# A change to a kernel

A Trainium2 kernel in raw Bass. Each change is traced through the code before it is run; then its result is given, and at the end why.

## The inputs

The reference program's inputs, by name, type and shape:

~~~text
x: float32 [8, 128, 512]
ctx_4096: float32 [8, 128, 512]
fside_Bx32xSxS2_0: float32 [8, 32, 128, 128]
mask_BxSxS2_bk0: bool [8, 128, 128]
L0_attn_up_w: float32 [128, 512]
L0_attn_gate_w: float32 [128, 512]
L0_attn_local_point: float32 [128]
L0_attn_local_approx_output: float32 [512, 128]
L0_attn_fuse_weight: float32 [512, 128, 6]
L0_attn_discount_factor: float32 [6]
L0_attn_ffn_gate_w: float32 [1248, 512]
L0_attn_ffn_up_w: float32 [1248, 512]
L0_attn_ffn_down_w: float32 [512, 1248]
L0_xattn_Wq: float32 [512, 4096]
L0_xattn_Wk: float32 [512, 4096]
L0_xattn_Wv: float32 [512, 4096]
L0_xattn_Wo: float32 [4096, 512]
L0_ffn_W_org: float32 [512, 512]
L0_ffn_lora_down: float32 [8, 512, 64]
L0_ffn_lora_up: float32 [8, 64, 512]
L0_ffn_lora_keys: float32 [8, 128]
L0_ffn_Wq: float32 [128, 512]
L1_attn_qkv_w: float32 [12288, 512]
L1_attn_out_w: float32 [512, 4096]
L1_attn_gate_w: float32 [4096, 512]
L1_attn_norm_w: float32 [4096]
L1_xattn_Wq: float32 [512, 512]
L1_xattn_Wk: float32 [512, 128]
L1_xattn_Wv: float32 [512, 128]
L1_xattn_Wo: float32 [512, 512]
L1_ffn_weight_q3: int8 [8192, 12]
L1_ffn_weight_norm: float32 [8192, 1]
L1_ffn_bias: float32 [512]
~~~

## The kernel

This version passes the check below. Parts that the changes do not touch are left out, as marked.

~~~python
import numpy as np
import concourse.bass as bass
from concourse import mybir
from contextlib import ExitStack
FP32 = mybir.dt.float32
F32R = mybir.dt.float32r
I32 = mybir.dt.int32
U8 = mybir.dt.uint8
ACT = mybir.ActivationFunctionType
ALU = mybir.AluOpType
AX = mybir.AxisListType
P = 128
B, S, D = 8, 128, 512
T = B * S
KC = D // P
HALF = T // 2
HB = B // 2
NSLOT, PIECE = 5, 1024
TAYLOR = 7
FG = 5
FPAD = FG * 256
HG = 16
E, R = 8, 64
KVH, GQ, HD = 8, 4, 16
EPS = 1e-5
MASKED = 1e30
PJ_PER = dict(ln=B, taylor=4, ffn=FG * 8, l0x=HG * 16, l0f=8, l1a=HG * 20, l1xv=4, l1x=4 * KC, l1f=4)
PJ_ORDER = ["ln0", "taylor", "ffn", "ln1", "l0x", "ln2", "l0f", "ln3", "l1a", "ln4", "l1xv", "l1x", "l1f", "ln5"]
OU_PER = dict(taylor=B, ffn=FG * B, l0x=HG * B, l0f=2 * B, l1a=HG * B, l1x=B, l1f=B)
OU_ORDER = ["taylor", "ffn", "l0x", "l0f", "l1a", "l1x", "l1f"]
CONSTS_IN = ["identity", "local_point", "discount", "bias", "lora_keys", "lora_wq", "expert_rows", "norm_w",
             "one", "block_mask", "q3", "q3_norm"]
FFN_STEPS = [("F", 0), ("F", 1), ("O", 0), ("F", 2), ("O", 1), ("F", 3), ("O", 2), ("O", 3)]
# ... lines 34 to 38 left out
def halves(engine, groups, half):
    last = groups - 1
    half((0, 0), None)
    with engine.Fori(0, last) as i:
        half((i, 1), (i, 0))
        half((i + 1, 0), (i, 1))
    half((last, 1), (last, 0))
    half(None, (last, 1))
def pairs(engine, pair):
    pair(0, True, False)
    with engine.Fori(1, B // 2 - 1) as i:
        pair(i, False, False)
    pair(B // 2 - 1, False, True)
def starts(order, per):
    at, out = 0, {}
    for name in order:
        out[name] = at
        at += per["ln" if name[:2] == "ln" else name]
    return out
PJ = starts(PJ_ORDER, PJ_PER)
HI = starts(PJ_ORDER, {k: v if k in ("ln", "l1x", "l1f") else 2 if k == "l1xv" else 0 for k, v in PJ_PER.items()})
OU = starts(OU_ORDER, OU_PER)
SC = dict(l0x=0, l1a=HG * B, l1x=2 * HG * B)
PV = dict(l0x=0, l1a=HG * B, l1x=2 * HG * B)
TP = dict(l0x=0, l1x=HG * B)
SLOT = dict(
# ... lines 65 to 69 left out
    l1a=[3 + FG + HG, 2 + FG + HG, 2 + FG + HG, 2 + HG, 2],
# ... lines 71 to 73 left out
def build(nc, a):
    ctx = ExitStack()
    with ctx:
        def sb(name, shape, dt=FP32):
            return ctx.enter_context(nc.sbuf_tensor(name, shape, dt))
        def psum(name):
            return ctx.enter_context(nc.psum_tensor(name, [P, 512], FP32))
        def sem(name):
            return ctx.enter_context(nc.semaphore(name))
        RAW = sb("raw", [P, NSLOT, PIECE])
        WH = sb("w_hi", [P, NSLOT, PIECE], F32R)
        WL = sb("w_lo", [P, NSLOT, PIECE], F32R)
        X = sb("x", [P, B, D])
        XTH = sb("xt_hi", [P, KC, T], F32R)
        XTL = sb("xt_lo", [P, KC, T], F32R)
        with ExitStack() as shared:
            Y = shared.enter_context(nc.sbuf_tensor("y", [P, B, D], FP32))
            SQ = shared.enter_context(nc.sbuf_tensor("sumsq", [P, B, 256], FP32))
            G = shared.enter_context(nc.sbuf_tensor("gate", [P, 2, 512], FP32))
            F = shared.enter_context(nc.sbuf_tensor("silu", [P, 2, 512], FP32))
        CH = sb("ctx_hi", [P, KC, T], F32R)
        CL = sb("ctx_lo", [P, KC, T], F32R)
        NA = 3840
        with ExitStack() as shared:
            QK = shared.enter_context(nc.sbuf_tensor("queries_keys", [P, 4, 512], FP32))
            VT = shared.enter_context(nc.sbuf_tensor("values", [P, HB, 256], FP32))
            TA = shared.enter_context(nc.sbuf_tensor("probs_turned", [P, 2, 256], FP32))
        AH = sb("act_hi", [P, NA], F32R)
        AL = sb("act_lo", [P, NA], F32R)
        with ExitStack() as shared:
            FS = shared.enter_context(nc.sbuf_tensor("side", [P, 2, HB, 2, S], FP32))
        KXH = sb("keys_hi", [P, 2, 512], F32R)
        KXL = sb("keys_lo", [P, 2, 512], F32R)
        with ExitStack() as shared:
            M = shared.enter_context(nc.sbuf_tensor("mask_bias", [P, B, S], FP32))
            MI = shared.enter_context(nc.sbuf_tensor("mask_int", [P, B, S // 4], I32))
            QI = shared.enter_context(nc.sbuf_tensor("q3_int", [P, 4, 64, 3], I32))
        VP = sb("values_padded", [P, 2, PIECE], F32R)
        PR = sb("probs", [P, 2, 512])
        DT = sb("decay", [P, 256])
        IDN = sb("identity", [P, P])
        BIAS = sb("bias", [P, D])
        Q3 = sb("q3_packed", [P, 4, 16 * 3], I32)
        QN = sb("q3_norm", [P, 4, 16])
        QT = sb("q3_tmp", [P, 4, 64], I32)
        QU = sb("q3_tmp2", [P, 4, 64], I32)
        QN2 = sb("q3_norm2", [P, 64])
        ST = sb("bn_stats", [P, B, 6])
        MV = sb("bn_mean_var", [P, B, 2])
        VE = sb("var_eps", [P, B])
        SD = sb("std", [P, B])
        RS = sb("rstd", [P, B])
        LP = sb("local_point", [P, 1])
        DC = sb("discount", [P, 6])
        CE = sb("coef_exp", [P, 6])
        MX = sb("row_max", [P, 4, 4])
        NM = sb("neg_max", [P, 4, 4])
        SU = sb("row_sum", [P, 4, 2])
        SM = sb("row_sum_min", [P, 2])
        RC = sb("row_recip", [P, 8])
        KEYS = sb("lora_keys", [P, E])
        LQ = sb("lora_wq", [P, KC, P])
        SEL = sb("expert_rows", [E, KC, P])
        XM = sb("x_sum", [P, KC, B])
        XM2 = sb("x_sum_lo", [P, KC, B])
        XM3 = sb("x_sum_all", [P, KC, B])
        LQT = sb("lora_q", [P, B])
        LS = sb("lora_exp", [B, E])
        LSM = sb("lora_stats", [B, 4])
        LCO = sb("lora_coef", [B, E])
        LCT = sb("lora_coef_t", [E, B])
        LCR = sb("lora_coef_rows", [P, KC, B])
        NW = sb("norm_w", [P, 2 * HG])
        ONE = sb("one", [P, 1])
        BM = sb("block_mask", [P, GQ])
        SS = sb("mean_sq", [P, B])
        SSD = sb("mean_sq_std", [P, B])
        YR = sb("y_scale", [P, B])
# ... lines 152 to 154 left out
        pv = psum("pv")
# ... lines 156 to 163 left out
        c_in, c_hi, c_ready = [sem("c_in0"), sem("c_in1")], sem("c_hi"), sem("c_ready")
# ... lines 165 to 167 left out
        pj_full, pj_hi, pj_done = sem("pj_full"), sem("pj_hi"), sem("pj_done")
        ou_full, x_done = sem("ou_full"), sem("x_done")
        sc_full, sc_done = sem("sc_full"), sem("sc_done")
        tp_full, pt_hi, tp_done = sem("tp_full"), sem("pt_hi"), sem("tp_done")
        pv_full, ct_hi, pv_done = sem("pv_full"), sem("ct_hi"), sem("pv_done")
        ce_ready, ta_d, ta_k, ta_t, ta_hi, ta_lo = (sem(n) for n in
            ("ce_ready", "ta_d", "ta_k", "ta_t", "ta_hi", "ta_lo"))
        ff_sg, ff_hi, ff_lo = (sem(n) for n in ("ff_sg", "ff_hi", "ff_lo"))
        m_ready, fm_ready = sem("m_ready"), [sem("fm_ready0"), sem("fm_ready1")]
        sx_nm, sx_exp, sx_sm, sx_rc, sx_pn = (sem(n) for n in ("sx_nm", "sx_exp", "sx_sm", "sx_rc", "sx_pn"))
        lf_sum, lf_pe, lf_v, lf_a, lf_hi, lf_lo = (sem(n) for n in
            ("lf_sum", "lf_pe", "lf_v", "lf_a", "lf_hi", "lf_lo"))
        y_zero, la_sg, la_sq, la_sqa, la_gfhi, la_gflo = (
            sem(n) for n in ("y_zero", "la_sg", "la_sq", "la_sqa", "la_gfhi", "la_gflo"))
        la_ss, la_v, la_a, la_y = sem("la_ss"), sem("la_v"), sem("la_a"), sem("la_y")
        pads_zero, pad_ready, on_done, lx_pn = (sem(n) for n in ("pads_zero", "pad_ready", "on_done", "lx_pn"))
        kr_full, kr_hi, kr_lo, kx_ready, lx_max, lx_nm, lx_exp, lx_rc, lx_on = (sem(n) for n in
            ("kr_full", "kr_hi", "kr_lo", "kx_ready", "lx_max", "lx_nm", "lx_exp", "lx_rc", "lx_on"))
        dq, w_deq, bias_added = sem("dq"), sem("w_deq"), sem("bias_added")
        def f32(ap):
            return ap.bitcast(FP32)
        def wslot(t, s, cols):
            return t[:, s, :].rearrange("p (c n) -> p c n", n=cols)
        def wpair(t, s, cols):
            return t[:, s:s + 2, :].rearrange("p s (c n) -> p (s c) n", n=cols)
        def heads_of(which, h, j):
            return QK[:, 2 * which + h, j * S:(j + 1) * S]
        def tile_b(t):
            return t[:, 3584:3840]
        def grp(t, m):
            return t[:, m * 512:(m + 1) * 512]
        def q1(t, c):
            return t[:, c * 256:(c + 1) * 256]
# ... lines 201 to 203 left out
        SUMS = SU[:, :, :].rearrange("p a b -> p (a b)")
        PADS = [(WH[:, 4, :], WL[:, 4, :]), (VP[:, 0, :], VP[:, 1, :])]
        FSF = FS[:, :, :, :, :].rearrange("p a b h s -> p (a b h s)")
        TY = [FSF[:, n * 512:(n + 1) * 512] for n in range(4)]
        MF = M[:, :, :].rearrange("p b s -> p (b s)")
        GT = [FSF[:, 0:256], FSF[:, 256:512]]
        SQT = [FSF[:, 512:768], FSF[:, 768:1024]]
        HF = [MF[:, 0:512], MF[:, 512:1024]]
        SG = PR[:, 0, :]
        def part(t, j):
            return t[:, j // 2, (j % 2) * 256:(j % 2 + 1) * 256]
        def score(j):
            return sc[j // 2][:, (j % 2) * 256:(j % 2 + 1) * 256]
        def turned_probs(j):
            return tp[:, (j % 2) * 256:(j % 2 + 1) * 256]
        def nth(base, i, per, j):
            return i * per + (base + j), (base + j) % 2
# ... lines 221 to 223 left out
        CONSTS = [IDN[:], LP[:], DC[:], BIAS[:], KEYS[:], LQ[:], SEL[:], NW[:], ONE[:], BM[:], Q3[:], QN[:]]
        @block.sync
        def _(sp):
            def load(s, k, src):
                if not isinstance(k, int) or k > 0:
                    sp.wait_ge(w_ready[s], k)
                sp.dma_start(RAW[:, s, :], src).then_inc(w_in[s], 16)
            def load_ctx(n, c):
                if n or c >= 2:
                    sp.wait_ge(c_ready, KC * n + max(c - 1, 0))
                sp.dma_start(FSF[:, (c % 2) * T:(c % 2 + 1) * T], a["ctx_t"][c]).then_inc(c_in[c % 2], 16)
            for n in range(2):
                sp.dma_start(X[:, n * HB:(n + 1) * HB, :],
                             a["x"][n * HB:(n + 1) * HB].rearrange("b p d -> p b d")).then_inc(x_in, 16)
            for dst, name in zip(CONSTS, CONSTS_IN):
                sp.dma_start(dst, a[name]).then_inc(consts_in, 16)
            for s in range(NSLOT):
                load(s, 0, a["taylor_w"][s])
            sp.dma_start(MI[:], a["mask"]).then_inc(mask_in, 16)
            for s in range(3):
                load(s, SLOT["ffn"][s], a["ffn_w"][0, s])
            sp.wait_ge(ta_lo, 2 * TAYLOR)
            load_ctx(0, 0)
            load_ctx(0, 1)
# ... lines 248 to 251 left out
            load_ctx(0, 3)
            sp.wait_ge(c_ready, KC)
            with sp.Fori(0, HG) as i:
                for s in range(4):
                    load(s, i + SLOT["l0x"][s], a["l0x_w"][bass.ds(i, 1), s].rearrange("a p n -> (a p) n"))
                for hf in range(2):
                    sp.wait_ge(sx_nm, i * B + (hf + 1) * HB)
                    sp.dma_start(FS[:, hf].rearrange("p b h s -> p (b h s)"),
                                 a["side"][bass.ds(i, 1), hf].rearrange("a p n -> (a p) n")).then_inc(fs_in[hf], 16)
            for s in range(NSLOT):
                load(s, SLOT["l0f"][s], a["l0f_w"][s])
            load(0, SLOT["l0f_up"], a["l0f_w"][NSLOT])
            with sp.Fori(0, HG) as i:
                for s in range(NSLOT):
                    load(s, i + SLOT["l1a"][s], a["l1a_w"][bass.ds(i, 1), s].rearrange("a p n -> (a p) n"))
                sp.wait_ge(sc_done, i * B + 2 + SC["l1a"])
                sp.dma_start(DT[:], a["decay"][bass.ds(i, 1)].rearrange("a p n -> (a p) n")).then_inc(dt_in, 16)
            for s in range(NSLOT):
                load(s, SLOT["l1x"][s], a["l1x_w"][s])
            sp.wait_ge(la_gflo, HG * B)
            for c in range(KC):
                load_ctx(1, c)
            for s in range(2):
                load(2 + s, SLOT["l1x_o"][s], a["l1x_w"][NSLOT + s])
            for b in range(B):
                sp.wait_ge(x_done, OU["l1f"] + b + 1)
                sp.dma_start(a["out"][b], X[:, b, :]).then_inc(out_done, 16)
            sp.wait_ge(out_done, 16 * B)
        @block.gpsimd
        def _(pool):
            def hold(*waits):
                for s, v in waits:
                    pool.wait_ge(s, v)
                pool.sem_inc(passed, 1)
            def split(s, k, free=None):
                pool.wait_ge(w_in[s], k * 16 + 16)
                hold(*([free] if free else []))
                pool.tensor_tensor(WH[:, s, :], RAW[:, s, :], ONE[:].broadcast_to((P, PIECE)), ALU.mult).then_inc(w_hi[s], 1)
                pool.wait_ge(w_hi[s], k + 1)
                pool.tensor_tensor(WL[:, s, :], RAW[:, s, :], f32(WH[:, s, :]), ALU.subtract).then_inc(w_ready[s], 1)
            def split_ctx(n):
                for c in range(KC):
                    src = FSF[:, (c % 2) * T:(c % 2 + 1) * T]
                    pool.wait_ge(c_in[c % 2], 16 * (2 * n + c // 2 + 1))
                    pool.tensor_tensor(CH[:, c, :], src, ONE[:].broadcast_to((P, T)), ALU.mult).then_inc(c_hi, 1)
                    pool.wait_ge(c_hi, KC * n + c + 1)
                    pool.tensor_tensor(CL[:, c, :], src, f32(CH[:, c, :]), ALU.subtract).then_inc(c_ready, 1)
# ... lines 299 to 309 left out
            with pool.Fori(0, HG) as i:
                for s, ahead in enumerate((6, 4, 0)):
                    split(s, i + SLOT["l0x"][s], (pj_full, i * 16 + (PJ["l0x"] - ahead)))
                for hf in range(2):
                    pool.wait_ge(fs_in[hf], i * 16 + 16)
                    for h in range(2):
                        pool.tensor_tensor(FS[:, hf, :, h, :], FS[:, hf, :, h, :], M[:, hf * HB:(hf + 1) * HB, :],
                                           ALU.add).then_inc(fm_ready[hf], 1)
                split(3, i + SLOT["l0x"][3], (ou_full, i * B + OU["l0x"]))
            split(0, SLOT["l0f"][0], (pj_full, PJ["l0x"] + HG * 16 - 6))
# ... lines 320 to 323 left out
            split(0, SLOT["l0f_up"], (ou_full, OU["l0f"] + B))
            pool.memset(Y[:], 0.0).then_inc(y_zero, 1)
            pool.memset(SQ[:], 0.0).then_inc(y_zero, 1)
            pool.wait_ge(ou_full, OU["l0f"] + 2 * B)
            with pool.Fori(0, HG) as i:
# ... lines 329 to 344 left out
            def pair(i, first, last):
                def pad_values(bb):
                    hold((pv_full, i * 16 + (PV["l1x"] + 8 * bb - 8)))
                    for t, pad in zip((AH, AL), PADS[bb % 2]):
                        src = f32(t[:, bass.ds(i * 256 + (V1 + bb * P), P)]).rearrange("p (k w) -> p k w", w=HD)
                        pool.tensor_tensor(pad.rearrange("p (k w) -> p k w", w=P)[:, :, 0:HD], src,
                                           ONE[:].unsqueeze(2).broadcast_to((P, KVH, HD)), ALU.mult).then_inc(pad_ready, 1)
                def block_keys(n, part):
                    t, kx = ((CH, KXH), (CL, KXL))[part]
                    if part == 0:
                        hold((sc_full, i * 16 + (SC["l1x"] + 2 * n - 2)))
                    keys = f32(t[:, n % KC, bass.ds(i * 256 + n // KC * S, S)])
                    pool.tensor_tensor(kx[:, n % 2, :].rearrange("p (j s) -> p j s", j=GQ),
                                       keys.unsqueeze(1).broadcast_to((P, GQ, S)),
                                       BM[:].unsqueeze(2).broadcast_to((P, GQ, S)), ALU.mult).then_inc(kx_ready, 1)
                if first:
                    for n in range(2):
# ... lines 362 to 364 left out
                for m in range(16):
                    hold((lx_rc, i * 16 + (m + 1)))
                    p = PR[:, m % 2, :].rearrange("p (h s) -> p h s", h=GQ)
                    pool.tensor_tensor(p, p, RC[:, m % 2 * GQ:(m % 2 + 1) * GQ].unsqueeze(2).broadcast_to((P, GQ, S)),
                                       ALU.mult).then_inc(lx_pn, 1)
                    if not (last and m >= 12):
                        block_keys(m // 2 + 2, m % 2)
# ... lines 372 to 377 left out
        def _(pe):
            def mm3(out, w, x, first=True, last=True):
                (wh, wl), (xh, xl) = w, x
                pe.matmul(out, wh, xh, start=first, stop=False)
                pe.matmul(out, wh, xl, start=False, stop=False)
                return pe.matmul(out, wl, xh, start=False, stop=last)
            def pj_free(n):
                if not isinstance(n, int) or n >= 2:
                    pe.wait_ge(pj_done, n - 1)
            def ou_free(n):
                if not isinstance(n, int) or n >= 2:
                    pe.wait_ge(x_done, n - 1)
            def layer_norm(l):
                for b in range(B):
                    n = PJ[f"ln{l}"] + b
                    pe.wait_ge(ln_x, B * l + b + 1)
                    pj_free(n)
                    for c in range(KC):
                        last = pe.transpose(pj[n % 2][:, c * P:(c + 1) * P], PR[:, b % 2, c * P:(c + 1) * P], IDN[:])
                    last.then_inc(pj_full, 1)
            def project(fill, w, x, width=512):
                n, bank = fill
                pj_free(n)
                for c in range(KC):
                    last = mm3(pj[bank][:, 0:width], w(c), x(c), c == 0, c == KC - 1)
                last.then_inc(pj_full, 1)
            def both(ts, f):
                return tuple(f(t) for t in ts)
            XT, C, W, A = (XTH, XTL), (CH, CL), (WH, WL), (AH, AL)
            def wide(x, hf):
                return lambda c: both(x, lambda t: t[:, c, hf * HALF:(hf + 1) * HALF])
            def rows(x, b):
                return lambda c: both(x, lambda t: t[:, c, b * S:(b + 1) * S])
            def wcols(s, j, cols=256, width=P):
                return lambda c: both(W, lambda t: wslot(t, s, cols)[:, c, j * width:(j + 1) * width])
            def wrows(s):
                return lambda c: both(W, lambda t: wpair(t, s, 512)[:, c, :])
            def ready(s, k):
                pe.wait_ge(w_ready[s], k + 1)
# ... lines 417 to 553 left out
            def l1a_half(now, before):
                for kind, n in L1A_STEPS:
                    if kind in "FS" and now:
                        i, hf = now
                    elif kind in "VO" and before:
                        i, hf = before
                        t = i * B + (hf * HB + n)
                    else:
                        continue
                    if kind == "F" and n < 6:
                        s = (0, 1, 3)[n // 2]
                        if hf == 0 and n % 2 == 0:
                            ready(s, i + SLOT["l1a"][s])
                        project(nth(PJ["l1a"], i, 20, hf * 10 + n), wcols(s, n % 2), wide(XT, hf))
                    elif kind == "F":
                        if hf == 0 and n == 6:
                            ready(2, i + SLOT["l1a"][2])
                        project(nth(PJ["l1a"], i, 20, hf * 10 + n), rows(XT, hf * HB + n - 6), wcols(2, 0, 256, 256), 256)
                    elif kind == "S":
                        pe.wait_ge(pj_done, i * 20 + (PJ["l1a"] + hf * 10 + 4))
                        pe.wait_ge(sc_done, i * B + (SC["l1a"] + hf * HB + 2))
                        for j in range(HB):
                            for h in range(2):
                                last = pe.matmul(score(j)[:, h * S:(h + 1) * S], heads_of(1, h, j), heads_of(0, h, j),
                                                 start=True, stop=True)
                            last.then_inc(sc_full, 1)
                    elif kind == "V":
                        if n == 0:
                            pe.wait_ge(pj_done, i * 20 + (PJ["l1a"] + hf * 10 + 10))
                        pe.wait_ge(sc_done, t + (SC["l1a"] + 3))
                        pe.wait_ge(pv_done, t + (PV["l1a"] + 1))
                        for h in range(2):
                            last = pe.matmul(pv[:, h * S:(h + 1) * S], VT[:, n, h * S:(h + 1) * S],
                                             part(PR, n)[:, h * S:(h + 1) * S], start=True, stop=True)
                        last.then_inc(pv_full, 1)
                    else:
                        m, bank = nth(OU["l1a"], i, B, hf * HB + n)
                        if hf == 0 and n == 0:
                            ready(4, i + SLOT["l1a"][4])
                        pe.wait_ge(la_gflo, t + 1)
                        ou_free(m)
                        for h in range(2):
                            last = mm3(ou[bank][:], both(A, lambda t: tile_b(t)[:, h * S:(h + 1) * S]),
                                       wcols(4, 0, 512, 512)(h), h == 0, h == 1)
                        last.then_inc(ou_full, 1)
# ... lines 599 to 630 left out
            def pair(i, first, last):
                def queries(f):
                    w = lambda c: both(W, lambda t: wpair(t, 0, 512)[:, c, f % KC * P:(f % KC + 1) * P])
                    x = lambda c: both(XT, lambda t: t[:, c, bass.ds(i * 256 + f // KC * 256, 256)])
                    project(nth(PJ["l1x"], i, KC, f), w, x, 256)
                def scores(m):
                    bb, c, u = m // 8 % 2, m // 2 % 4, m % 2
                    n, bank = nth(SC["l1x"], i, 16, m)
                    if m % 16 in (0, 2, 4, 6):
                        pe.wait_ge(pj_done, i * KC + (PJ["l1x"] + m // 16 * KC + c + 1))
                    if u == 0:
                        pe.wait_ge(kx_ready, i * 16 + (2 * (m // 2) + 2))
                    pe.wait_ge(lx_exp, i * 16 + (m + 1))
                    r = slice(64 * u, 64 * u + 64)
                    mm3(sc[bank][:], both(A, lambda t: q1(t, c)[r, bb * S:(bb + 1) * S]),
                        both((KXH, KXL), lambda t: t[r, (m // 2) % 2, :])).then_inc(sc_full, 1)
                def transposes(m):
                    n, bank = nth(TP["l1x"], i, 16, m)
                    pe.wait_ge(lx_pn, i * 16 + (m + 1))
                    pe.wait_ge(tp_done, n + 2)
                    for h in range(GQ):
                        done = pe.transpose(tp[:, h * S:(h + 1) * S], PR[:, bank, h * S:(h + 1) * S], IDN[:])
                    done.then_inc(tp_full, 1)
                def values(m):
                    bb, k = m // 8, m % 8
                    out = (pv, ou[1])[bb % 2]
                    n, bank = nth(TP["l1x"], i, 16, m)
                    if k == 0:
                        pe.wait_ge(pad_ready, i * 4 + (2 * bb + 2))
                        if not (first and bb == 0):
                            pe.wait_ge(on_done, i * 2 + bb)
                    pe.wait_ge(tp_done, n + 3)
                    mm3(out[:], tuple(t[:, 112 * k:112 * k + P] for t in PADS[bb % 2]),
                        both(A, lambda t: t[:, PT1 + bank * 512:PT1 + (bank + 1) * 512]),
                        k == 0, k == 7).then_inc(pv_full, 1)
                def output(bb):
                    pe.wait_ge(on_done, i * 2 + (2 + bb))
                    pe.wait_ge(x_done, i * 2 + (OU["l1x"] + bb))
                    for c in range(KC):
                        done = mm3(ou[0][:], both(A, lambda t: t[:, ON1 + c * P:ON1 + (c + 1) * P]),
                                   wrows(2)(c), c == 0, c == KC - 1)
                    done.then_inc(ou_full, 1)
# ... lines 673 to 710 left out
        @block.scalar
        def _(act):
            def hi(fill, dst, src, scale=1.0):
                act.wait_ge(pj_full, fill[0] + 1)
                act.activation(dst, src, ACT.Copy, scale=scale).then_inc(pj_hi, 1)
            def layer_norm(l):
                act.wait_ge(ln_var, l + 1)
                act.activation(SD[:], VE[:], ACT.Sqrt).then_inc(ln_std, 1)
                for b in range(B):
                    n, bank = nth(PJ[f"ln{l}"], 0, 0, b)
                    hi((n, bank), XTH[:, :, b * S:(b + 1) * S], pj[bank][:].rearrange("p (c s) -> p c s", c=KC))
            act.sem_inc(lx_exp, 2)
            act.sem_inc(la_sq, 1)
            act.wait_ge(consts_in, 16 * len(CONSTS))
            act.activation(CE[:], DC[:], ACT.Exp, scale=-1.0).then_inc(ce_ready, 1)
            layer_norm(0)
            for hf in range(2):
                for m in range(TAYLOR):
                    if hf:
                        act.wait_ge(*((ta_used, m + 1) if m < TAYLOR - 1 else (ou_full, OU["taylor"] + HB)))
                    act.wait_ge(ta_t, hf * TAYLOR + m + 1)
                    act.activation(grp(AH, m), TY[3 * (m % 2)], ACT.Copy,
                                   scale=CE[:, m - 1:m] if m else 1.0).then_inc(ta_hi, 1)
            def ffn_half(now, before):
                for kind, f in FFN_STEPS:
# ... lines 736 to 751 left out
            def l0x_half(now, before):
                for kind, n in L0X_STEPS:
# ... lines 754 to 760 left out
                    def exps(j):
                        act.wait_ge(sx_nm, i * B + (hf * HB + j + 9))
                        for h in range(2):
                            p = part(PR, j)[:, h * S:(h + 1) * S]
                            last = act.activation(p, p, ACT.Exp, bias=NM[:, j, h:h + 1], accum_out=SU[:, j, h:h + 1])
                        last.then_inc(sx_exp, 1)
# ... lines 767 to 782 left out
                    else:
                        act.wait_ge(pv_full, t + 1)
                        act.wait_ge(ou_full, t + OU["l0x"])
                        act.activation(tile_b(AH), pv[:, 0:256], ACT.Copy).then_inc(ct_hi, 1)
            halves(act, HG, l0x_half)
            layer_norm(2)
            act.wait_ge(lf_v, 3)
            act.activation(LS[:], sc[1][0:B, 0:E], ACT.Exp, bias=LSM[:, 1:2], scale=P ** -0.5,
                           accum_out=LSM[:, 2:3]).then_inc(lf_a, 1)
            for hf in range(2):
                if hf:
                    act.wait_ge(ou_full, OU["l0f"] + B + HB)
                for e in range(KC):
                    n, bank = nth(PJ["l0f"], 0, 0, hf * 4 + e)
                    act.wait_ge(pj_done, n + 1)
                    act.activation(grp(AH, e), TY[bank], ACT.Copy).then_inc(lf_hi, 1)
            layer_norm(3)
            act.wait_ge(y_zero, 2)
            def l1a_half(now, before):
                for kind, n in L1A_STEPS:
                    if kind in "FS" and now:
                        i, hf = now
                    elif kind == "V" and before:
                        i, hf = before
                        t = i * B + (hf * HB + n)
                    else:
                        continue
                    if kind == "F":
                        m, bank = nth(PJ["l1a"], i, 20, hf * 10 + n)
                        act.wait_ge(pj_full, m + 1)
                        if n in (4, 5):
                            act.wait_ge(pv_done, i * B + (PV["l1a"] + hf * HB + 1))
                            act.activation(G[:, n - 4, :], pj[bank][:], ACT.Sigmoid).then_inc(la_sg, 1)
                        else:
                            x = n if n < 4 else n - 2
                            w = 512 if n < 4 else 256
                            act.activation(F[:, x % 2, 0:w], pj[bank][:, 0:w], ACT.Sigmoid).then_inc(la_sg, 1)
                    elif kind == "V":
                        bank = n % 2
                        act.wait_ge(pv_full, t + (PV["l1a"] + 1))
                        act.wait_ge(la_sqa, t + 1)
                        act.activation(SQT[bank], pv[:, 0:256], ACT.Square).then_inc(la_sq, 1)
                        act.wait_ge(pv_done, t + (PV["l1a"] + 2))
                        act.wait_ge(ou_full, t + OU["l1a"])
                        act.activation(tile_b(AH), GT[bank], ACT.Copy).then_inc(la_gfhi, 1)
            halves(act, HG, l1a_half)
            act.wait_ge(la_v, 1)
            act.activation(SSD[:], SS[:], ACT.Sqrt).then_inc(la_a, 1)
            layer_norm(4)
            for hf in range(2):
                if hf:
                    for f in range(2):
                        fill = nth(PJ["l1xv"], 0, 0, 2 + f)
                        hi(fill, AH[:, V1 + f * HALF:V1 + (f + 1) * HALF], pj[fill[1]][:])
                act.wait_ge(kr_full, hf + 1)
                for m, bank in enumerate(key_banks[hf]):
                    act.activation(CH[:, m, hf * HALF:(hf + 1) * HALF], bank[:], ACT.Copy).then_inc(kr_hi, 1)
            for s in range(2, 4):
                act.wait_ge(w_in[s], (SLOT["l1x_o"][s - 2] + 1) * 16)
                act.activation(WH[:, s, :], RAW[:, s, :], ACT.Copy).then_inc(w_hi[s], 1)
            def pair(i, first, last):
                def queries(f):
                    fill = nth(PJ["l1x"], i, KC, f)
                    hi(fill, q1(AH, f % KC), pj[fill[1]][:, 0:256])
                def exps(m):
                    n, bank = nth(0, i, 16, m)
                    act.wait_ge(lx_nm, n + 1)
                    for h in range(GQ):
                        at = bank * GQ + h
                        done = act.activation(PR[:, bank, h * S:(h + 1) * S], sc[bank][:, h * S:(h + 1) * S], ACT.Exp,
                                              bias=NM[:, bank, h:h + 1], scale=HD ** -0.5,
                                              accum_out=SUMS[:, at:at + 1])
                    done.then_inc(lx_exp, 1)
                def heads(bb):
                    act.wait_ge(pv_full, i * 16 + (PV["l1x"] + 8 * bb + 8))
                    act.wait_ge(ou_full, i * 2 + (OU["l1x"] + bb))
                    act.activation(AH[:, ON1:ON1 + 512], (pv, ou[1])[bb % 2][:], ACT.Copy).then_inc(lx_on, 1)
                if first:
                    for c in range(KC):
                        queries(c)
                    exps(0)
                for m in range(16):
# ... lines 865 to 871 left out
                    act.wait_ge(tp_full, n + 1)
                    act.wait_ge(pv_full, i * 16 + (PV["l1x"] + m - 1))
                    act.activation(AH[:, PT1 + bank * 512:PT1 + (bank + 1) * 512], tp[:], ACT.Copy).then_inc(pt_hi, 1)
                    if m == 1 and not first:
# ... lines 876 to 886 left out
        def _(dve):
            def lo(fill, hi_at, dst, src, hi_part, scale=None):
                dve.wait_ge(pj_hi, hi_at + 1)
                if scale is None:
                    dve.tensor_tensor(dst, src, f32(hi_part), ALU.subtract).then_inc(pj_done, 1)
                else:
                    dve.scalar_tensor_tensor(dst, src, scale, f32(hi_part), ALU.mult, ALU.subtract).then_inc(pj_done, 1)
            def add_output(n, bank, dst):
                dve.wait_ge(ou_full, n + 1)
                dve.tensor_tensor(dst, dst, ou[bank][:], ALU.add).then_inc(x_done, 1)
            def add_output_b(n, bank, b):
                add_output(n, bank, X[:, b, :])
            def add_last(n, bank, b):
                add_output(n, bank, X[:, b, :])
                dve.wait_ge(x_done, n + 1)
                dve.bn_stats(ST[:, b, :], X[:, b, :]).then_inc(ln_stat, 1)
            def layer_norm(l):
                if l == 4:
                    dve.wait_ge(la_y, B)
                elif l:
                    dve.wait_ge(x_done, OU[{1: "l0x", 2: "l0f", 3: "l1a", 5: "l1f"}[l]])
                if l in (0, 4):
                    for b in range(B):
                        dve.bn_stats(ST[:, b, :], X[:, b, :]).then_inc(ln_stat, 1)
                dve.wait_ge(ln_stat, B * (l + 1))
                for b in range(B):
                    last = dve.bn_aggr(MV[:, b, :], ST[:, b, :])
                last.then_inc(ln_aggr, 1)
                dve.wait_ge(ln_aggr, l + 1)
                dve.tensor_scalar(VE[:], MV[:, :, 1], EPS, None, ALU.add).then_inc(ln_var, 1)
                dve.wait_ge(ln_std, l + 1)
                dve.reciprocal(RS[:], SD[:]).then_inc(ln_rstd, 1)
                dve.wait_ge(ln_rstd, l + 1)
                def turned(b):
                    n, bank = nth(PJ[f"ln{l}"], 0, 0, b)
                    at = (slice(None), slice(None), slice(b * S, (b + 1) * S))
                    lo((n, bank), HI[f"ln{l}"] + b, XTL[at], pj[bank][:].rearrange("p (c s) -> p c s", c=KC), XTH[at])
                for b in range(B):
                    if b >= 2:
                        dve.wait_ge(pj_full, PJ[f"ln{l}"] + b - 1)
                    dve.tensor_scalar(PR[:, b % 2, :], X[:, b, :], MV[:, b, 0:1], RS[:, b:b + 1],
                                      ALU.subtract, ALU.mult).then_inc(ln_x, 1)
                    if b >= 2:
                        turned(b - 2)
                turned(B - 2)
                turned(B - 1)
            def dequantise():
                steps = [0]
                def step(ins):
                    steps[0] += 1
                    ins.then_inc(dq, 1)
                    dve.wait_ge(dq, steps[0])
                SHR, SHL, AND, OR = ALU.logical_shift_right, ALU.logical_shift_left, ALU.bitwise_and, ALU.bitwise_or
# ... lines 940 to 970 left out
            def taylor_outputs(hf):
                for b in range(HB):
                    dve.wait_ge(ou_full, OU["taylor"] + hf * HB + b + 1)
                    xb = X[:, hf * HB + b, :]
                    dve.tensor_tensor(xb, xb, taylor_banks[hf][b][:], ALU.add).then_inc(x_done, 1)
# ... lines 976 to 1012 left out
                def chunk_lo(i, hf, j):
                    dve.wait_ge(ff_hi, i * 4 + (2 * hf + j + 1))
                    g = 2 * hf + j
                    dve.tensor_tensor(grp(AL, g), HF[j], f32(grp(AH, g)), ALU.subtract).then_inc(ff_lo, 1)
# ... lines 1017 to 1044 left out
            def l0x_half(now, before):
                def biased_max(i, hf, j):
# ... lines 1047 to 1057 left out
                    dve.tensor_scalar(NM[:, j, 0:2], MX[:, j, 0:2], -1.0, MASKED / 10,
                                      ALU.mult, ALU.min).then_inc(sx_nm, 1)
                def normalise(i, hf, j):
                    t = i * B + (hf * HB + j)
                    dve.wait_ge(sx_exp, t + 1)
                    dve.tensor_scalar(SM[:], SU[:, j, :], 1e-30, None, ALU.max).then_inc(sx_sm, 1)
                    dve.wait_ge(sx_sm, t + 1)
                    dve.reciprocal(RC[:, 0:2], SM[:]).then_inc(sx_rc, 1)
                    dve.wait_ge(sx_rc, t + 1)
                    p = part(PR, j).rearrange("p (h s) -> p h s", h=2)
                    dve.tensor_tensor(p, p, RC[:, 0:2].unsqueeze(2).broadcast_to((P, 2, S)), ALU.mult).then_inc(sx_pn, 1)
                for kind, n in L0X_STEPS:
                    if kind in "FS" and now:
# ... lines 1071 to 1086 left out
                    elif kind == "V":
                        dve.wait_ge(ct_hi, t + 1)
                        dve.tensor_tensor(tile_b(AL), pv[:, 0:256], f32(tile_b(AH)), ALU.subtract).then_inc(pv_done, 1)
                    else:
                        m, bank = nth(OU["l0x"], i, B, hf * HB + n)
# ... lines 1092 to 1096 left out
            for dst, t in ((XM, XTH), (XM2, XTL)):
                dve.tensor_reduce(dst[:].rearrange("p c b -> p (c b)"),
                                  f32(t[:]).rearrange("p c (b s) -> p (c b) s", b=B), axis=AX.X, op=ALU.add).then_inc(lf_sum, 1)
            dve.wait_ge(lf_sum, 2)
            dve.tensor_tensor(XM3[:], XM[:], XM2[:], ALU.add).then_inc(lf_sum, 1)
            for b in range(B):
                n, bank = nth(OU["l0f"], 0, 0, b)
                add_output(n, bank, X[:, b, :])
            dve.wait_ge(lf_pe, 1)
            dve.tensor_scalar(LQT[:], sc[0][:, 0:B], 1.0 / S, None, ALU.mult).then_inc(lf_v, 1)
            dve.wait_ge(lf_pe, 2)
            dve.tensor_reduce(LSM[:, 0:1], sc[1][0:B, 0:E], axis=AX.X, op=ALU.max).then_inc(lf_v, 1)
            dve.wait_ge(lf_v, 2)
            dve.tensor_scalar(LSM[:, 1:2], LSM[:, 0:1], -P ** -0.5, None, ALU.mult).then_inc(lf_v, 1)
            dve.wait_ge(lf_a, 1)
            dve.reciprocal(LSM[:, 3:4], LSM[:, 2:3]).then_inc(lf_v, 1)
            dve.wait_ge(lf_v, 4)
            dve.tensor_scalar(LCO[:], LS[:], LSM[:, 3:4], None, ALU.mult).then_inc(lf_v, 1)
            dve.wait_ge(lf_pe, 3)
            dve.tensor_copy(LCT[:], sc[0][0:E, 0:B]).then_inc(lf_v, 1)
# ... lines 1117 to 1119 left out
            for hf in range(2):
                for e in range(KC):
                    n, bank = nth(PJ["l0f"], 0, 0, hf * 4 + e)
                    dve.wait_ge(pj_full, n + 1)
                    dve.tensor_tensor(TY[bank].rearrange("p (b s) -> p b s", b=HB),
                                      pj[bank][:].rearrange("p (b s) -> p b s", b=HB),
                                      LCR[:, e, hf * HB:(hf + 1) * HB].unsqueeze(2).broadcast_to((P, HB, S)),
                                      ALU.mult).then_inc(pj_done, 1)
                    dve.wait_ge(lf_hi, hf * 4 + e + 1)
                    dve.tensor_tensor(grp(AL, e), TY[bank], f32(grp(AH, e)), ALU.subtract).then_inc(lf_lo, 1)
# ... lines 1130 to 1132 left out
            layer_norm(3)
            dve.wait_ge(y_zero, 2)
            def l1a_half(now, before):
                def decayed(i, hf, j):
                    t = i * B + (hf * HB + j)
                    if hf == 0 and j == 0:
                        dve.wait_ge(dt_in, i * 16 + 16)
                    dve.wait_ge(sc_full, i * B + (SC["l1a"] + hf * HB + 2 * (j // 2) + 2))
                    dve.tensor_tensor(part(PR, j), score(j), DT[:], ALU.mult).then_inc(sc_done, 1)
                for kind, n in L1A_STEPS:
                    if kind in "FS" and now:
                        i, hf = now
                    elif kind in "VO" and before:
                        i, hf = before
                        t = i * B + (hf * HB + n)
                    else:
                        continue
                    if kind == "F":
                        m, bank = nth(PJ["l1a"], i, 20, hf * 10 + n)
                        dve.wait_ge(la_sg, m + (1 - PJ["l1a"]))
                        if n in (4, 5):
                            g = G[:, n - 4, :]
                            dve.tensor_scalar(g, g, NW[:, bass.ds(i * 2 + (n - 4), 1)], None, ALU.mult).then_inc(pj_done, 1)
                        else:
                            x = n if n < 4 else n - 2
                            dst = QK[:, n, :] if n < 4 else VT[:, n - 6, :]
                            w = dst.shape[1]
                            dve.tensor_tensor(dst, F[:, x % 2, 0:w], pj[bank][:, 0:w], ALU.mult).then_inc(pj_done, 1)
                        if n in (6, 7):
                            decayed(i, hf, n - 4)
                    elif kind == "S":
                        decayed(i, hf, 0)
                        decayed(i, hf, 1)
                    elif kind == "V":
                        bank, b = n % 2, hf * HB + n
                        dve.wait_ge(la_sq, t + 2)
                        dve.tensor_tensor(GT[bank].rearrange("p (h s) -> p h s", h=2),
                                          pv[:, 0:256].rearrange("p (h s) -> p h s", h=2),
                                          G[:, :, n * S:(n + 1) * S], ALU.mult).then_inc(pv_done, 1)
                        dve.tensor_tensor(SQ[:, b, :], SQ[:, b, :], SQT[bank], ALU.add).then_inc(la_sqa, 1)
                        dve.wait_ge(la_gfhi, t + 1)
                        dve.tensor_tensor(tile_b(AL), GT[bank], f32(tile_b(AH)), ALU.subtract).then_inc(la_gflo, 1)
                    else:
                        m, bank = nth(OU["l1a"], i, B, hf * HB + n)
                        add_output(m, bank, Y[:, hf * HB + n, :])
            halves(dve, HG, l1a_half)
            dve.wait_ge(la_ss, 1)
            dve.tensor_scalar(SS[:], tp[:, 0:B], 1.0 / (2 * HG * P), EPS, ALU.mult, ALU.add).then_inc(la_v, 1)
            dve.wait_ge(la_a, 1)
            dve.reciprocal(YR[:], SSD[:]).then_inc(la_v, 1)
            dve.wait_ge(la_v, 2)
            for b in range(B):
                dve.scalar_tensor_tensor(X[:, b, :], Y[:, b, :], YR[:, b:b + 1], X[:, b, :],
                                         ALU.mult, ALU.add).then_inc(la_y, 1)
            layer_norm(4)
            for hf in range(2):
# ... lines 1189 to 1205 left out
            def pair(i, first, last):
                def queries(f):
                    fill = nth(PJ["l1x"], i, KC, f)
                    lo(fill, i * KC + (HI["l1x"] + f), q1(AL, f % KC), pj[fill[1]][:, 0:256], q1(AH, f % KC))
                def row_max(m):
                    n, bank = nth(SC["l1x"], i, 16, m)
                    dve.wait_ge(sc_full, n + 1)
                    dve.tensor_reduce(MX[:, bank, :], sc[bank][:].rearrange("p (h s) -> p h s", h=GQ),
                                      axis=AX.X, op=ALU.max).then_inc(lx_max, 1)
                    dve.wait_ge(lx_max, i * 16 + (m + 1))
                    dve.tensor_scalar(NM[:, bank, :], MX[:, bank, :], -HD ** -0.5, None, ALU.mult).then_inc(lx_nm, 1)
                def row_recip(m):
                    dve.wait_ge(lx_exp, i * 16 + (m + 3))
                    at = slice(m % 2 * GQ, (m % 2 + 1) * GQ)
                    dve.reciprocal(RC[:, at], SUMS[:, at]).then_inc(lx_rc, 1)
                def turned_lo(m):
                    n, bank = nth(0, i, 16, m)
                    dve.wait_ge(pt_hi, n + 1)
                    at = slice(PT1 + bank * 512, PT1 + (bank + 1) * 512)
                    dve.tensor_tensor(AL[:, at], tp[:], f32(AH[:, at]), ALU.subtract).then_inc(tp_done, 1)
                def heads(bb):
                    dve.wait_ge(lx_on, i * 2 + (bb + 1))
                    at = slice(ON1, ON1 + 512)
                    dve.tensor_tensor(AL[:, at], (pv, ou[1])[bb % 2][:], f32(AH[:, at]), ALU.subtract).then_inc(on_done, 1)
                def add(bb):
                    n = i * 2 + (OU["l1x"] + bb)
                    rows = X[:, bass.ds(i * 2 + bb, 1), :].rearrange("p a d -> p (a d)")
                    add_output(n, 0, rows)
                    dve.wait_ge(x_done, n + 1)
                    dve.bn_stats(ST[:, bass.ds(i * 2 + bb, 1), :].rearrange("p a d -> p (a d)"), rows).then_inc(ln_stat, 1)
# ... lines 1236 to 1266 left out
            for b in range(B):
                dve.tensor_tensor(X[:, b, :], X[:, b, :], BIAS[:], ALU.add).then_inc(bias_added, 1)
            for b in range(B):
                n, bank = nth(OU["l1f"], 0, 0, b)
                dve.wait_ge(bias_added, b + 1)
                add_output(n, bank, X[:, b, :])
def arr(a):
    return np.ascontiguousarray(a)
def blocks(w):
    return w.reshape(-1, P, w.shape[-1]).transpose(1, 0, 2)
def kernel(**inputs):
# ... lines 1278 to 1289 left out
    def in_cols(w):
        return w.reshape(-1, 256, KC, P).transpose(0, 3, 2, 1).reshape(-1, P, PIECE)
    def out_rows(w):
        return w.reshape(-1, 2, P, 512).transpose(0, 2, 1, 3).reshape(-1, P, PIECE)
    def square(w):
        return blocks(w).reshape(P, 2, PIECE).transpose(1, 0, 2)
# ... lines 1296 to 1303 left out
    l1a = np.stack([in_cols(qkv[n]) for n in range(3)] + [in_cols(g[L1 + "gate_w"]), out_rows(g[L1 + "out_w"].T)], 1)
# ... lines 1305 to 1310 left out
    side = g["fside_Bx32xSxS2_0"].reshape(2, HB, HG, 2, S, S).transpose(2, 0, 4, 1, 3, 5).reshape(HG, 2, P, 1024)
# ... lines 1312 to 1331 left out
    for name, v in arrays.items():
        v = arr(v)
        sent["in_" + name] = v
        aps[name] = nc.dram_tensor("in_" + name, v.shape, mybir.dt.from_np(v.dtype), kind="ExternalInput").ap()
    aps["out"] = nc.dram_tensor("out_x", (B, S, D), FP32, kind="ExternalOutput").ap()
# ... lines 1337 to 1340 left out
~~~

## The check

Each version is built for the chip and then run in the instruction-level simulator with its race detector on. The run must end, and the outputs must be finite and agree with the reference within bounds. A version can fail by a data race, a semaphore race, a deadlock, NaN or inf, wrong values, a read of memory that it has not written, or a refusal by the build. The simulator fills memory that was never written with NaN and refuses most reads of bytes that still belong to an earlier tile.

## Change 1, to the kernel above

~~~diff
--- before.py
+++ after.py
@@ -177,8 +177,8 @@
         sx_nm, sx_exp, sx_sm, sx_rc, sx_pn = (sem(n) for n in ("sx_nm", "sx_exp", "sx_sm", "sx_rc", "sx_pn"))
         lf_sum, lf_pe, lf_v, lf_a, lf_hi, lf_lo = (sem(n) for n in
             ("lf_sum", "lf_pe", "lf_v", "lf_a", "lf_hi", "lf_lo"))
-        y_zero, la_sg, la_sq, la_sqa, la_gfhi, la_gflo = (
-            sem(n) for n in ("y_zero", "la_sg", "la_sq", "la_sqa", "la_gfhi", "la_gflo"))
+        y_zero, la_sg, la_gt, la_sqa, la_gfhi, la_gflo = (
+            sem(n) for n in ("y_zero", "la_sg", "la_gt", "la_sqa", "la_gfhi", "la_gflo"))
         la_ss, la_v, la_a, la_y = sem("la_ss"), sem("la_v"), sem("la_a"), sem("la_y")
         pads_zero, pad_ready, on_done, lx_pn = (sem(n) for n in ("pads_zero", "pad_ready", "on_done", "lx_pn"))
         kr_full, kr_hi, kr_lo, kx_ready, lx_max, lx_nm, lx_exp, lx_rc, lx_on = (sem(n) for n in
@@ -269,6 +269,7 @@
             for s in range(NSLOT):
                 load(s, SLOT["l1x"][s], a["l1x_w"][s])
             sp.wait_ge(la_gflo, HG * B)
+            sp.wait_ge(la_sqa, HG * B + 2)
             for c in range(KC):
                 load_ctx(1, c)
             for s in range(2):
@@ -720,7 +721,6 @@
                     n, bank = nth(PJ[f"ln{l}"], 0, 0, b)
                     hi((n, bank), XTH[:, :, b * S:(b + 1) * S], pj[bank][:].rearrange("p (c s) -> p c s", c=KC))
             act.sem_inc(lx_exp, 2)
-            act.sem_inc(la_sq, 1)
             act.wait_ge(consts_in, 16 * len(CONSTS))
             act.activation(CE[:], DC[:], ACT.Exp, scale=-1.0).then_inc(ce_ready, 1)
             layer_norm(0)
@@ -798,6 +798,7 @@
                     act.activation(grp(AH, e), TY[bank], ACT.Copy).then_inc(lf_hi, 1)
             layer_norm(3)
             act.wait_ge(y_zero, 2)
+            act.wait_ge(pv_done, PV["l1a"] + 1)
             def l1a_half(now, before):
                 for kind, n in L1A_STEPS:
                     if kind in "FS" and now:
@@ -811,7 +812,8 @@
                         m, bank = nth(PJ["l1a"], i, 20, hf * 10 + n)
                         act.wait_ge(pj_full, m + 1)
                         if n in (4, 5):
-                            act.wait_ge(pv_done, i * B + (PV["l1a"] + hf * HB + 1))
+                            if not isinstance(i, int) or i or hf:
+                                act.wait_ge(la_gt, i * B + hf * HB)
                             act.activation(G[:, n - 4, :], pj[bank][:], ACT.Sigmoid).then_inc(la_sg, 1)
                         else:
                             x = n if n < 4 else n - 2
@@ -819,12 +821,11 @@
                             act.activation(F[:, x % 2, 0:w], pj[bank][:, 0:w], ACT.Sigmoid).then_inc(la_sg, 1)
                     elif kind == "V":
                         bank = n % 2
-                        act.wait_ge(pv_full, t + (PV["l1a"] + 1))
-                        act.wait_ge(la_sqa, t + 1)
-                        act.activation(SQT[bank], pv[:, 0:256], ACT.Square).then_inc(la_sq, 1)
-                        act.wait_ge(pv_done, t + (PV["l1a"] + 2))
+                        act.wait_ge(la_gt, t + 1)
                         act.wait_ge(ou_full, t + OU["l1a"])
                         act.activation(tile_b(AH), GT[bank], ACT.Copy).then_inc(la_gfhi, 1)
+                        act.wait_ge(la_sqa, t + 1)
+                        act.activation(SQT[bank], pv[:, 0:256], ACT.Square).then_inc(pv_done, 1)
             halves(act, HG, l1a_half)
             act.wait_ge(la_v, 1)
             act.activation(SSD[:], SS[:], ACT.Sqrt).then_inc(la_a, 1)
@@ -1165,13 +1166,14 @@
                         decayed(i, hf, 1)
                     elif kind == "V":
                         bank, b = n % 2, hf * HB + n
-                        dve.wait_ge(la_sq, t + 2)
+                        dve.wait_ge(pv_full, t + (PV["l1a"] + 1))
                         dve.tensor_tensor(GT[bank].rearrange("p (h s) -> p h s", h=2),
                                           pv[:, 0:256].rearrange("p (h s) -> p h s", h=2),
-                                          G[:, :, n * S:(n + 1) * S], ALU.mult).then_inc(pv_done, 1)
-                        dve.tensor_tensor(SQ[:, b, :], SQ[:, b, :], SQT[bank], ALU.add).then_inc(la_sqa, 1)
+                                          G[:, :, n * S:(n + 1) * S], ALU.mult).then_inc(la_gt, 1)
                         dve.wait_ge(la_gfhi, t + 1)
                         dve.tensor_tensor(tile_b(AL), GT[bank], f32(tile_b(AH)), ALU.subtract).then_inc(la_gflo, 1)
+                        dve.wait_ge(pv_done, t + (PV["l1a"] + 2))
+                        dve.tensor_tensor(SQ[:, b, :], SQ[:, b, :], SQT[bank], ALU.add).then_inc(la_sqa, 1)
                     else:
                         m, bank = nth(OU["l1a"], i, B, hf * HB + n)
                         add_output(m, bank, Y[:, hf * HB + n, :])
~~~

### Trace

1. Diff, in order.
 - Names: `la_sq` goes, `la_gt` comes; the semaphore count is unchanged.
 - SP: adds `wait_ge(la_sqa, HG * B + 2)` before `load_ctx(1, c)`, which writes FSF.
 - ScalarE prologue: `sem_inc(la_sq, 1)` goes.
 - ScalarE before `l1a_half`: adds `wait_ge(pv_done, PV["l1a"] + 1)`.
 - ScalarE F steps 4 and 5: the gate on G moves from `pv_done` to `la_gt`.
 - ScalarE V: GT copy first, then Square; Square now increments `pv_done`.
 - VectorE V: waits `pv_full`, multiplies and increments `la_gt`, writes the low part, waits `pv_done`, then does the SQ add.

2. Starting values. PV["l1a"] is HG*B = 128. In l0x each tile's `pv_done` increment is on VectorE, 128 in all. TensorE's first l1a wait is `t + (PV["l1a"] + 1)` = 129, so the passing code needs an initial credit of 1, given in a line left out. The new ScalarE wait needs the same 129. Can it hang? TensorE's V for t=0 needs the identical value before any l1a increment, so it is reachable.

3. Two engines now increment `pv_done`. Can their increments mix? ScalarE waits for 129, meaning all 128 VectorE increments plus the credit, before its first l1a increment, which gives 130. In l1a VectorE no longer increments it. In l1x the printed `heads` increments `on_done`. So TensorE's wait for 129 + t is met by ScalarE's Square t-1 alone. That is what `act.wait_ge(pv_done, PV["l1a"] + 1)` closes.

4. Values by hand.
 - t=0: TensorE passes 129 and fills pv; `pv_full` becomes 129. VectorE waits 0+129 and multiplies; `la_gt`=1. ScalarE waits `la_gt` 1 and `ou_full` OU["l1a"], then copies; `la_gfhi`=1. VectorE subtracts; `la_gflo`=1. ScalarE waits `la_sqa` 1, squares; `pv_done`=130. VectorE waits 0+130 and adds.
 - t=60: the waits are `pv_full` 189, `la_gt` 61, `la_gfhi` 61, `pv_done` 190.
 - t=127: they are 256, 128, 128, 257. Each counter is met exactly by the same tile's increment.

5. What is the credit on `la_sqa`? The wait for t+1 at t=0 needs at least 1, and two SQT banks suit a credit of 2: tile t then requires the add of t-2. The SP wait for 130 is met only with a credit of at least 2. The incrementing line is left out. The two-bank scheme and the matching old threshold both fit 2, though the printed lines do not prove it. With a credit of 1 SP would hang; this stays a residual risk.

6. pv accesses. Could VectorE's GT read collide with ScalarE's Square read? The Trainium skill's PSUM page counts simultaneous reads by two engines in one bank and quadrant as a collision. Square comes after `la_gt` >= t+1, so the GT read is finished. VectorE touches no pv again until `pv_full` of t+1. TensorE's refill waits `pv_done` of t, which Square posts. All three accesses are chained.

7. GT[bank]. VectorE's write at t must follow ScalarE's copy at t-2: VectorE already waited `la_gfhi` t-1. VectorE's subtraction reads its own product; `la_gfhi` t+1 comes from a copy that waited `la_gt` t+1, so the same-engine read-after-write has a semaphore chain. The subtraction's read at t-2 is finished before the write at t: VectorE waited `pv_done` of t-1, posted by Square t-1, which follows the copy of t-1, whose `ou_full` wait needs O(t-2), and TensorE's O(t-2) waited `la_gflo` t-1.

8. SQT[bank] and SQ. Square at t overwrites the bank the add of t-2 read; `la_sqa` >= t+1 covers it at credit 2. The add waits Square t. SQ[:, b] is next read eight tiles later; the `pv_done` wait at t follows a Square that waited for the add of t-2, so add t-8 is finished.

9. Tile AH/AL. Copy t overwrites what O(t-1) reads. `ou_full` >= t+OU["l1a"] covers it, and the AL write follows `la_gfhi`.

10. G. At i=0, hf=0 no wait is issued, correctly, as no l1a read of G exists. At (0,1) the wait is 4, after GT tiles 0 to 3. For (i+1,0) it is (i+1)*8; inside the loop i is a register, so `not isinstance(i, int)` short-circuits. At the last half (15,1) it is 124. Is VectorE's in-place scaling of G visible to the GT multiply? TensorE's V at n=0 waited `pj_done` up to hf*10+10, which counts those scalings, and the multiply waits `pv_full`. Closed.

11. Before PR and VT reuse by VectorE, `la_sq` implied that TensorE had read them. The new `pv_full` wait states that directly.

12. Could the new order deadlock? TensorE's V(t+1) now needs Square t, hence copy t, hence O(t-1). Formerly it needed Square t, which followed only copy t-1 and hence O(t-2). So a list issuing V(t+1) before O(t-1) would hang. L1A_STEPS is left out. If it delays O by one position, as FFN_STEPS delays O against F, the order is V0, V1, O0, V2, O1. There V2 needs O0, already issued. Across halves V0 needs the former O2, also earlier in that shape. For VectorE, low part t already needed O(t-1), so its added wait brings no new dependence on TensorE. ScalarE's `la_gt` wait needs GT t, which comes after VectorE steps of the same list positions. No printed cycle appears.

13. Tail. SP's context load overwrites GT and SQT: bytes of FSF 0 to 1023 in elements. `la_gflo` 128 covers GT, but the last add now comes after it, so `la_sqa` 130 is needed and present. TensorE's sum over SQ for `la_ss` is left out; the add formerly preceded `la_gflo` on VectorE and now follows it, so its wait can no longer be on `la_gflo` alone. That line is not printed, and no fault follows from what is.

14. Operands: every instruction keeps its engine, shapes and dtypes; ScalarE and VectorE may both read PSUM. No space grows.

15. Weighing: no printed line yields a fault. The riskiest new access is ScalarE's late Square read of pv, held between `la_gt` t+1 and TensorE's wait for `pv_done`. Among the residual risks, a step list deeper than one tile and a hidden `la_sqa` credit of 1 would each hang. The forecast is a pass.

Verdict before the run: it passes the check (chance of passing: 82 in 100).

### Result

The version passed the check. It also gave the right result on a Trainium2 chip.

## Why change 1 passed

A near version failed with a data race:

~~~text
RaceCondition: Single-core race (core 0)
WRITE(side) without proper synchronization with prior op READ(side) which is DVE instruction #2562, but this WRITE is only synchronized with DVE instructions through #2561. The current op is SDMA packets on HWDGE queue of SP (qSPDynamicHW) engines 0,1,2,3,4,5,6,7,8,9,10,11,12,13,14,15 (#242 on engine 0).
Prior Instruction I-8048 : DVE TensorTensor wait:S[pv_done]>=257 out=[dt.float32@sumsq_set+1792:[[2048, 128], [1, 256]]] in=[dt.float32@sumsq_set+1792:[[2048, 128], [1, 256]], dt.float32@side_set+768:[[2048, 128], [1, 256]]] op=AluOpType.add  update:S[la_sqa]++1
[cut]
~~~

From that version to this one:

~~~diff
--- before.py
+++ after.py
@@ -270,4 +270,5 @@
                 load(s, SLOT["l1x"][s], a["l1x_w"][s])
             sp.wait_ge(la_gflo, HG * B)
+            sp.wait_ge(la_sqa, HG * B + 2)
             for c in range(KC):
                 load_ctx(1, c)
~~~

The weakest place is the tail, where SP reloads the side buffer. `load_ctx(1, 0)` writes FSF[0:1024], and `SQT[1]` is FSF[768:1024]. Before the change VectorE issued the SQ add ahead of the subtraction that posts `la_gflo`, and the passing kernel relied on `sp.wait_ge(la_gflo, HG * B)`. The change moves the add behind that subtraction, so `la_gflo` at 128 no longer covers the last read of SQT.

The near version lacks only `sp.wait_ge(la_sqa, HG * B + 2)`. Its message names the pair: SP's DMA write to side against DVE #2562, an add reading `side_set+768` after `pv_done` >= 257. That value is 127 + 128 + 2, so it is the add of tile 127. The write was ordered only through #2561. The added wait needs 128 adds plus a credit of 2, so it includes that last add.

The deciding rule, from the message and the code, is that a DMA write must be ordered after the last read of its bytes. A semaphore posted by the preceding instruction does not do that.

In the loop, pv stays chained: `pv_full`, the GT product, `la_gt`, copy and Square, `pv_done`, then TensorE's refill. `act.wait_ge(pv_done, PV["l1a"] + 1)` separates VectorE's old increments from ScalarE's new ones. The version also gave the right result on the chip.

The trace in hindsight. Step 13 decided it: it found that the last add now follows the `la_gflo` post and that `la_sqa` at 130 is needed, which is the near version's race. Steps 3 and 6 closed the shared counter and the pv bank.

Among the places that rested on left-out lines are the `la_sqa` credit in step 5, L1A_STEPS in step 12 (a guess from FFN_STEPS), and TensorE's wait before the SQ sum in step 13. The run ended, so the credit is at least 2 and the step list has no deadlock. The absence of a reported race supports a credit of exactly 2 and an adequate wait before the SQ sum; those lines remain unprinted.

To carry over. When a change moves an instruction behind the one whose semaphore guarded a buffer's reuse, recheck every waiter on that semaphore, including the DMA reload after the loop, and recount the last trip against the moved instruction's own counter.
